# A change to a kernel

A Trainium2 kernel in Tile for eight cores. Each change is traced through the code before it is run; then its result is given, and at the end why.

## The inputs

From the reference program:

~~~python
kernel_name = 'mk_early_fusion_d1_tok_img768_r4_cf69c9'
~~~

The reference program's inputs, by name, type and shape, before any split over the cores:

~~~text
x: bfloat16 [128, 3, 224, 224]
txt: bfloat16 [128, 77, 192]
L0_tok_W: bfloat16 [192, 768]
L0_tok_b: bfloat16 [192]
L0_tok_pos: bfloat16 [1, 196, 192]
L0_attn_theta: bfloat16 [96]
L0_attn_W_combine: bfloat16 [192, 96]
L0_ffn_router_w: bfloat16 [192, 4]
L0_ffn_router_b: bfloat16 [4]
L0_ffn_w1: bfloat16 [4, 192, 192]
L0_ffn_b1: bfloat16 [4, 192]
L0_ffn_w2: bfloat16 [4, 192, 192]
L0_ffn_b2: bfloat16 [4, 192]
~~~

## The kernel

This version passes the check below.

~~~python
import math
import numpy as np
from concourse import bass, mybir
from concourse.libnrt import CoreAddress, get_fabric, logical_to_physical_core_id
BF = mybir.dt.bfloat16
F32 = mybir.dt.float32
I32 = mybir.dt.int32
ALU = mybir.AluOpType
ACTF = mybir.ActivationFunctionType
PE = mybir.EngineType.PE
POOL = mybir.EngineType.Pool
SP = mybir.EngineType.SP
ACT = mybir.EngineType.Activation
NI = 16
GI = 4
NG = NI // GI
NT = 2 * GI + 1
S = 274
SP_ = 278
RO, T0, T1 = 0, 18, 146
TOFF = (T0, T1)
HST = 2 * S
STR = 4 * HST + SP_
BW = STR // 5
RND = 12582912.0
TWO_PI = 6.283185
BIG = 1.0e30
PIECES = [(g_, tuple(range(GI)), 0, NT) for g_ in range(NG - 1)] + [(NG - 1, (0, 1, 2), 0, 6), (NG - 1, (3, 4), 6, NT)]
def input_shard_spec():
    b = ("core_a", "core_b", "hbm")
    return {"x": (b, None, None, None), "txt": (b, None, None)}
def _route(arm):
    tgt = arm.logical - arm.logical % 8
    phys = logical_to_physical_core_id(tgt % 128, arm.node_id_4)
    dst = CoreAddress.from_physical(phys)
    mask = get_fabric().get_dma_mask(arm.pa.rid, int(arm.pa.se_id), dst.rid, int(dst.se_id))
    return dst.pnc, dst.rid, mask
def _arm_of(arm, r):
    base = arm.logical - arm.logical % 8
    return [a for a in (type(arm)(k, n=128) for k in range(128)) if a.logical == base + r][0]
def kernel(tc, ins, outs):
    nc = tc.nc
    out = outs[0]
    x, txt = ins["x"], ins["txt"]
    v, s, g, t = nc.vector, nc.scalar, nc.gpsimd, nc.tensor
    from contextlib import ExitStack
    es = ExitStack()
    with es:
        P = lambda name, bufs, **k: es.enter_context(tc.tile_pool(name=name, bufs=bufs, **k))
        cp = P("const", 1)
        xp = P("xp", 6)
        hp = P("hp", 2)
        vp = P("vp", 2)
        wk = P("wk", 2)
        ep = P("ep", 2)
        fp = P("fp", 1)
        dp = P("dram", 1, space=bass.MemoryType.DRAM)
        pss = P("pss", 2, space=bass.MemoryType.PSUM)
        psm = P("psm", 2, space=bass.MemoryType.PSUM)
        def mtile(shape, dt=F32):
            return psm.tile(shape, dt, name="m", tag="m")
        def stile():
            return pss.tile([128, 3, 512], F32, name="sc", tag="sc")
        rv = [dp.tile([7, len(im), 273, 192], BF, name=f"rv{c}") for c, (gi, im, k0, k1) in enumerate(PIECES)]
        wnat = cp.tile([128, 2, 768], BF, name="wnat")
        W = ins["L0_tok_W"]
        nc.sync.dma_start(out=wnat[:, 0, :], in_=W[0:128, :])
        nc.sync.dma_start(out=wnat[0:64, 1, :], in_=W[128:192, :])
        def inline(name, arr):
            tb = nc.inline_tensor(np.ascontiguousarray(arr.astype(np.float32)))
            tl = cp.tile(list(arr.shape), BF, name=name)
            g.dma_start(out=tl[:], in_=tb[:])
            return tl
        ident = inline("ident", np.eye(128))
        sel = np.zeros((128, GI, 128))
        for b in range(GI):
            for j in range(4):
                for i in range(17):
                    sel[32 * b + i, b, 32 * j + i] = 1
        sel = inline("sel", sel)
        bd = np.zeros((128, 3, 4, 9))
        for j in range(4):
            bd[32 * j:32 * j + 32, :, j, :] = 1
        bd = inline("bd", bd.reshape(128, 108))
        mk = np.zeros((96, 4))
        for p in range(96):
            mk[p, (p // 8) % 4] = 1
        mkr = inline("mkr", np.repeat(mk, 32, axis=1).reshape(96, 4, 32))
        mkt = nc.inline_tensor(np.ascontiguousarray(mk.astype(np.float32)))
        mask4 = cp.tile([96, 4], F32, name="mask4")
        halfpi = cp.tile([128, 1], F32, name="halfpi")
        v.memset(halfpi[:], math.pi / 2)
        xts, hG = {}, {}
        def load_txt(gi):
            hg = hp.tile([128, NT, 192], BF, name="hg", bufs=3)
            g.memset(hg[:, 8, :], 0.0)
            for b in range(GI):
                nc.sync.dma_start(out=hg[32 * b:32 * b + 17, 8, :], in_=txt[gi * GI + b, 60:77, :])
            for b in range(GI):
                nc.sync.dma_start(out=hg[98:128, 2 * b:2 * b + 2, :], in_=txt[gi * GI + b, 0:60, :].rearrange("(p j) d -> p j d", j=2))
            hG[gi] = hg
        def load_img(im):
            xt = xp.tile([96, 3137], BF, name="xt")
            src = x[im].rearrange("c (h p) w -> c p h w", p=16)
            for c in range(3):
                nc.sync.dma_start(out=xt[16 * c:16 * c + 16, 1:3137].rearrange("p (h w) -> p h w", h=14), in_=src[c])
            for c in range(3):
                nc.sync.dma_start(out=xt[48 + 16 * c:64 + 16 * c, 0:3136].rearrange("p (h w) -> p h w", h=14), in_=src[c])
            xts[im] = xt
        load_img(0)
        posb = cp.tile([98, 2, 192], F32, name="posb")
        pos_t = cp.tile([98, 2, 192], BF, name="pos_t")
        nc.sync.dma_start(out=pos_t[:], in_=ins["L0_tok_pos"][0].rearrange("(p j) d -> p j d", j=2))
        b_t = cp.tile([98, 192], BF, name="b_t")
        nc.sync.dma_start(out=b_t[:], in_=ins["L0_tok_b"][None, :].broadcast_to([98, 192]))
        th = cp.tile([128, 96], BF, name="th")
        nc.sync.dma_start(out=th[:], in_=ins["L0_attn_theta"][None, :].broadcast_to([128, 96]))
        load_txt(0)
        nc.sync.dma_start(out=mask4[:], in_=mkt[:])
        for im in range(1, GI):
            load_img(im)
        wcn = cp.tile([128, 2, 96], BF, name="wcn")
        nc.sync.dma_start(out=wcn[:, 0, :], in_=ins["L0_attn_W_combine"][0:128, :])
        nc.sync.dma_start(out=wcn[0:64, 1, :], in_=ins["L0_attn_W_combine"][128:192, :])
        wp = cp.tile([128, 2, 8, 2, 48], BF, name="wp")
        for k, n in ((0, 128), (1, 64)):
            for par in range(2):
                v.tensor_copy(wp[0:n, k, :, par, :], wnat[0:n, k, :].rearrange("h (q m r) -> h r m q", m=8, r=2)[:, par])
        wt = cp.tile([96, 8, 192], BF, name="wt")
        for mh in range(2):
            for k, n, o in ((0, 128, 0), (1, 64, 128)):
                ps = mtile([96, 4, n], BF)
                for m in range(4):
                    t.transpose(ps[:, m, :], wp[0:n, k, 4 * mh + m, :, :].rearrange("h r q -> h (r q)"), ident[0:n, 0:n])
                v.tensor_copy(wt[:, 4 * mh:4 * mh + 4, o:o + n], ps[:])
        v.tensor_tensor(posb[:], pos_t[:], b_t[:, None, :].broadcast_to([98, 2, 192]), op=ALU.add)
        def reduce_turns(u, f, tmp):
            v.tensor_scalar(tmp, u, 0.25, RND, op0=ALU.add, op1=ALU.add)
            v.scalar_tensor_tensor(f, tmp, RND, u, op0=ALU.subtract, op1=ALU.subtract, reverse1=True)
        ct = cp.tile([128, 96], BF, name="ct")
        thu = cp.tile([128, 96], F32, name="thu")
        thw = cp.tile([128, 96], F32, name="thw")
        thf = cp.tile([128, 96], F32, name="thf")
        rwa = cp.tile([128, 4], BF, name="rwa")
        rwb = cp.tile([128, 4], BF, name="rwb")
        rb = cp.tile([128, 4], BF, name="rb")
        w1a = cp.tile([128, 4, 192], BF, name="w1a")
        w1b = cp.tile([128, 4, 192], BF, name="w1b")
        w2c = cp.tile([128, 6, 192], BF, name="w2c")
        b2a = cp.tile([128, 192], BF, name="b2a")
        wcT = cp.tile([96, 192], BF, name="wcT")
        atRs = [cp.tile([128, 96], BF, name=f"atR{i}") for i in range(2)]
        dpads = [cp.tile([128, NT, 128], BF, name=f"dpad{i}") for i in range(2)]
        zps = [cp.tile([128, NT, 256], BF, name=f"zp{i}") for i in range(2)]
        def load_consts():
            w1 = ins["L0_ffn_w1"]
            g.memset(rwb[64:128], 0.0)
            g.memset(w1b[64:128], 0.0)
            g.memset(w1b[64:68], -BIG)
            g.memset(b2a[:], 0.0)
            for i in range(2):
                g.memset(atRs[i][:], 0.0)
                g.memset(dpads[i][:], 0.0)
                g.memset(zps[i][:, :, 192:256], 0.0)
            nc.sync.dma_start(out=rwa[:], in_=ins["L0_ffn_router_w"][0:128, :])
            nc.sync.dma_start(out=rwb[0:64], in_=ins["L0_ffn_router_w"][128:192, :])
            nc.sync.dma_start(out=rb[:], in_=ins["L0_ffn_router_b"][None, :].broadcast_to([128, 4]))
            nc.sync.dma_start(out=w1a[:], in_=w1[:, 0:128, :].rearrange("e k h -> k e h"))
            nc.sync.dma_start(out=w1b[0:64], in_=w1[:, 128:192, :].rearrange("e k h -> k e h"))
            for e in range(4):
                nc.sync.dma_start(out=w1b[64 + e:65 + e, e, :], in_=ins["L0_ffn_b1"][e:e + 1, :])
            nc.sync.dma_start(out=w2c[:], in_=ins["L0_ffn_w2"].rearrange("e h d -> (e h) d").rearrange("(c k) d -> k c d", k=128))
            nc.sync.dma_start(out=b2a[64:68, :], in_=ins["L0_ffn_b2"][:, :])
        def wc_prep():
            ps = mtile([96, 192], BF)
            t.transpose(ps[:, 0:128], wcn[:, 0, :], ident[:])
            t.transpose(ps[:, 128:192], wcn[0:64, 1, :], ident[0:64, 0:64])
            v.tensor_copy(wcT[:], ps[:])
        def bn(st, src, k):
            v.bn_stats(st[:, k, :], src[:, k, :])
        def ln_stats(st, a0, a1):
            n = a1 - a0
            mvt = wk.tile([128, 6, NT], F32, name="mv", tag="mv", bufs=3)
            mean, var, y, a, d, rs = (mvt[:, i, 0:n] for i in range(6))
            st = st[:, a0:a1]
            me, mo = st[:, :, 1], st[:, :, 4]
            v.tensor_tensor(d, me, mo, op=ALU.subtract)
            v.tensor_tensor(var, st[:, :, 2], st[:, :, 5], op=ALU.add)
            v.scalar_tensor_tensor(d, d, 0.25, d, op0=ALU.mult, op1=ALU.mult)
            v.tensor_scalar(var, var, 1.0 / 192, 1e-5, op0=ALU.mult, op1=ALU.add)
            v.tensor_tensor(var, var, d, op=ALU.add)
            v.tensor_tensor(mean, me, mo, op=ALU.add)
            v.tensor_single_scalar(y.bitcast(I32), var.bitcast(I32), 1, op=ALU.logical_shift_right)
            v.tensor_scalar_mul(mean, mean, 0.5)
            v.tensor_scalar(y.bitcast(I32), y.bitcast(I32), -1.0, float(0x5F3759DF), op0=ALU.mult, op1=ALU.add)
            for _ in range(3):
                v.scalar_tensor_tensor(a, y, -0.5, y, op0=ALU.mult, op1=ALU.mult)
                v.tensor_tensor(a, a, var, op=ALU.mult)
                v.scalar_tensor_tensor(y, a, 1.5, y, op0=ALU.add, op1=ALU.mult)
            return mean, y, rs
        VG, ST = {}, {}
        def start_group(gi):
            va = vp.tile([128, NT, 12, 9], BF, name="va")
            g.memset(va[:, :, :, 8:9], 1.0)
            qq = vp.tile([128, NT, 128], BF, name="qq")
            g.memset(qq[:, :, 96:128], 0.0)
            qT = vp.tile([96, GI, SP_], BF, name="qT")
            g.memset(qT[:, :, S:SP_], 0.0)
            qM = vp.tile([96, GI, 4, SP_], BF, name="qM")
            qR = vp.tile([96, GI, 128], BF, name="qR")
            vb = vp.tile([128, GI, 108], BF, name="vb")
            VG[gi] = (va, qq, qT, qM, qR, vb)
            ST[gi] = wk.tile([128, NT, 6], F32, name="sta", tag="sta")
        def embed(im):
            gi, b = im // GI, im % GI
            xt, hg = xts[im], hG[gi]
            ps = mtile([98, 2, 192])
            for j in range(2):
                for m in range(8):
                    c0 = 1 + 2 * m + 16 * j
                    t.matmul(ps[:, j, :], xt[0:96, c0:c0 + 32 * 97 + 1:32], wt[:, m, :], start=(m == 0), stop=(m == 7))
            v.tensor_tensor(hg[0:98, 2 * b:2 * b + 2, :], ps[:], posb[:], op=ALU.add)
            bn(ST[gi], hg, 2 * b)
            bn(ST[gi], hg, 2 * b + 1)
        def ln_cos_a(gi, a0, a1):
            hg = hG[gi]
            mean, y, rs = ln_stats(ST[gi], a0, a1)
            n = a1 - a0
            v.tensor_scalar_mul(rs, y, 1.0 / (2 * math.pi))
            u = wk.tile([128, NT, 96], F32, name="u", bufs=1)
            w = wk.tile([128, NT, 96], F32, name="w", bufs=1)
            for k in range(n):
                v.tensor_scalar(u[:, k, :], hg[:, a0 + k, 0:96], mean[:, k:k + 1], rs[:, k:k + 1], op0=ALU.subtract, op1=ALU.mult)
            f = wk.tile([128, NT, 96], F32, name="f", bufs=1)
            reduce_turns(u[:, 0:n], f[:, 0:n], w[:, 0:n])
            return f
        def ln_cos_b(gi, a0, a1, f):
            n = a1 - a0
            va, qq = VG[gi][:2]
            c = wk.tile([128, NT, 96], BF, name="c", bufs=1)
            s.activation(c[:, 0:n], f[:, 0:n], ACTF.Sin, bias=halfpi[:], scale=TWO_PI)
            v.tensor_tensor(qq[:, a0:a1, 0:96], c[:, 0:n], ct[:, None, :].broadcast_to([128, n, 96]), op=ALU.mult)
            g.tensor_copy(va[:, a0:a1, :, 0:8], qq[:, a0:a1, 0:96].rearrange("p n (h d) -> p n h d", d=8))
        def prep_vb(gi):
            va, vb = VG[gi][0], VG[gi][5]
            ps = mtile([128, GI, 108])
            for b in range(GI):
                t.matmul(ps[:, b, :], sel[:, b, :], va[:, 8, :, :].rearrange("p h d -> p (h d)"), start=True, stop=True, skip_group_check=True)
            v.tensor_tensor(vb[:], ps[:], bd[:, None, :].broadcast_to([128, GI, 108]), op=ALU.mult)
        def prep(gi, b0, n, eng):
            va, qq, qT, qM, qR, vb = VG[gi]
            ps = mtile([128, n, SP_], BF)
            for i in range(n):
                b = b0 + i
                for k, o, w_, idn in ((8, RO, 18, ident[:, 32 * b:32 * b + 18]), (2 * b, T0, 128, ident[:]), (2 * b + 1, T1, 128, ident[:])):
                    t.transpose(ps[:, i, o:o + w_], qq[:, k, :], idn)
            v.tensor_copy(qT[:, b0:b0 + n, 0:S], ps[0:96, :, 0:S])
            eng.tensor_tensor(qR[:, b0:b0 + n].rearrange("p n (j k) -> p n j k", j=4), qT[:, b0:b0 + n, None, 0:32].broadcast_to([96, n, 4, 32]), mkr[:, None].broadcast_to([96, n, 4, 32]), op=ALU.mult)
            for j in range(4):
                eng.tensor_scalar_mul(qM[:, b0:b0 + n, j, :], qT[:, b0:b0 + n], mask4[:, j:j + 1])
        def scores(im, k, E):
            gi, b = im // GI, im % GI
            va, qq, qT, qM, qR, vb = VG[gi]
            sc = stile()
            lo, hi = BW * k, BW * (k + 1)
            segs = []
            for j in range(4):
                for tt in range(2):
                    a0 = HST * j + S * tt
                    segs.append((a0, a0 + S, j, tt))
            segs.append((4 * HST, STR, None, None))
            for a0, a1, j, tt in segs:
                a, e = max(lo, a0), min(hi, a1)
                if a >= e:
                    continue
                for gr in range(3):
                    rows = slice(32 * gr, 32 * gr + 32)
                    if j is None:
                        w_ = qR[rows, b, :]
                    else:
                        w_ = qM[rows, b, j, TOFF[tt]:TOFF[tt] + 128]
                    t.matmul(sc[:, gr, a - lo:e - lo], w_, qT[rows, b, a - a0:e - a0], start=True, stop=True, skip_group_check=True)
            s.activation(E[:, :, lo:hi], sc[:, :, 0:BW], ACTF.Exp, scale=1.0 / math.sqrt(8.0))
        def pv_mm(im, E, pv, si):
            gi, b = im // GI, im % GI
            va, vb = VG[gi][0], VG[gi][5]
            so = (T0, T1, RO)[si]
            for gr in range(3):
                t.matmul(pv[:, si, 36 * gr:36 * gr + 36], E[:, gr, 4 * HST + so:4 * HST + so + 128], vb[:, b, 36 * gr:36 * gr + 36], start=(si == 0 and gr == 0), stop=False, skip_group_check=True)
                for j in range(4):
                    hd = 4 * gr + j
                    for tt in range(2):
                        o = HST * j + S * tt + so
                        t.matmul(pv[:, si, 9 * hd:9 * hd + 9], E[:, gr, o:o + 128], va[:, 2 * b + tt, hd, :], start=False, stop=(si == 2 and gr == 2 and j == 3 and tt == 1), skip_group_check=True)
        def tail_thunks(im, E, h2, atR, st2):
            gi, b = im // GI, im % GI
            box = {}
            def a():
                box["pv"] = mtile([128, 3, 108])
                pv_mm(im, E, box["pv"], 0)
            def a2():
                pv_mm(im, E, box["pv"], 1)
            def a3():
                pv = box["pv"]
                pv_mm(im, E, pv, 2)
                pvh = pv[:].rearrange("p s (h d) -> p s h d", d=9)
                rc = wk.tile([128, 3, 12], F32, name="rc")
                v.reciprocal(rc[:], pvh[:, :, :, 8])
                at = wk.tile([128, 2, 96], BF, name="at")
                v.tensor_tensor(at[:].rearrange("p s (h d) -> p s h d", d=8), pvh[:, 0:2, :, 0:8], rc[:, 0:2, :, None].broadcast_to([128, 2, 12, 8]), op=ALU.mult)
                v.tensor_tensor(atR[32 * b:32 * b + 17].rearrange("p (h d) -> p h d", d=8), pvh[0:17, 2, :, 0:8], rc[0:17, 2, :, None].broadcast_to([17, 12, 8]), op=ALU.mult)
                box["at"] = at
            def c():
                ps = mtile([96, 2, 128], BF)
                for j in range(2):
                    t.transpose(ps[:, j, :], box["at"][:, j, :], ident[:])
                aT = wk.tile([96, 2, 128], BF, name="aT")
                v.tensor_copy(aT[:], ps[:])
                box["aT"] = aT
            def d():
                ps = mtile([128, 2, 192])
                for j in range(2):
                    t.matmul(ps[:, j, :], box["aT"][:, j, :], wcT[:], start=True, stop=True, skip_group_check=True)
                v.tensor_tensor(h2[:, 2 * b:2 * b + 2, :], ps[:], hG[gi][:, 2 * b:2 * b + 2, :], op=ALU.add)
                bn(st2, h2, 2 * b)
                bn(st2, h2, 2 * b + 1)
            return [a, a2, a3, c, d]
        def attn_rem(gi, h2, atR, st2):
            ps = mtile([96, 128], BF)
            t.transpose(ps[:], atR[:], ident[:])
            aT = wk.tile([96, 128], BF, name="aTr")
            v.tensor_copy(aT[:], ps[:])
            ps = mtile([128, 192])
            t.matmul(ps[:], aT[:], wcT[:], start=True, stop=True)
            v.tensor_tensor(h2[:, 8, :], ps[:], hG[gi][:, 8, :], op=ALU.add)
            bn(st2, h2, 8)
        def ffn_thunks(pi, h2, st2):
            gi, ims, a0, a1 = PIECES[pi]
            n = a1 - a0
            z = zps[pi % 2]
            dpad = dpads[pi % 2]
            box = {}
            pre, mid, post = [], [], []
            def p0():
                mean, y, rs = ln_stats(st2, a0, a1)
                for k in range(n):
                    v.tensor_scalar(z[:, k, 0:192], h2[:, a0 + k, :], mean[:, k:k + 1], y[:, k:k + 1], op0=ALU.subtract, op1=ALU.mult)
                hz = fp.tile([128, NT, 192], BF, name="hz", bufs=2)
                g.tensor_tensor(hz[:, 0:n], h2[:, a0:a1], z[:, 0:n, 0:192], op=ALU.add)
                box["hz"] = hz
                box["za"] = fp.tile([128, NT, 128], BF, name="za", bufs=2)
                box["zb"] = fp.tile([128, NT, 128], BF, name="zb", bufs=2)
            pre.append(p0)
            def ptr(k0, m, which):
                def f():
                    ps = mtile([128, 8, 128], BF)
                    for k in range(m):
                        t.transpose(ps[:, k, :], z[:, k0 + k, 128 * which:128 * which + 128], ident[:])
                    dst = box["zb"] if which else box["za"]
                    v.tensor_copy(dst[:, k0:k0 + m, :], ps[:, 0:m, :])
                return f
            for which in range(2):
                for k0 in range(0, n, 5):
                    pre.append(ptr(k0, min(5, n - k0), which))
            def router():
                za, zb = box["za"], box["zb"]
                lp = mtile([128, NT, 4])
                for k in range(n):
                    t.matmul(lp[:, k, :], za[:, k, :], rwa[:], start=True, stop=False, skip_group_check=True)
                    t.matmul(lp[:, k, :], zb[:, k, :], rwb[:], start=False, stop=True, skip_group_check=True)
                lgt = fp.tile([128, NT, 4], F32, name="lg")
                lg = lgt[:, 0:n]
                v.tensor_tensor(lg, lp[:, 0:n], rb[:, None, :].broadcast_to([128, n, 4]), op=ALU.add)
                mx = fp.tile([128, NT], F32, name="mx")
                v.tensor_reduce(mx[:, 0:n], lg, axis=mybir.AxisListType.X, op=ALU.max)
                get = fp.tile([128, NT, 4], F32, name="ge")
                ge = get[:, 0:n]
                v.tensor_tensor(ge, lg, mx[:, 0:n, None].broadcast_to([128, n, 4]), op=ALU.is_ge)
                v.tensor_copy(dpad[:, 0:n, 64:65], ge[:, :, 0:1])
                for e in range(1, 4):
                    v.tensor_tensor(dpad[:, 0:n, 64 + e:65 + e], ge[:, :, e - 1:e], ge[:, :, e:e + 1], op=ALU.is_lt)
                    if e < 3:
                        v.tensor_tensor(ge[:, :, e:e + 1], ge[:, :, e - 1:e], ge[:, :, e:e + 1], op=ALU.max)
            pre.append(router)
            def onehot(k0, m):
                def f():
                    ps = mtile([128, 8, 128], BF)
                    for k in range(m):
                        t.transpose(ps[:, k, :], dpad[:, k0 + k, :], ident[:])
                    v.tensor_copy(box["zb"][64:68, k0:k0 + m, :], ps[64:68, 0:m, :])
                return f
            for k0 in range(0, n, 5):
                pre.append(onehot(k0, min(5, n - k0)))
            w1af = w1a[:].rearrange("p e h -> p (e h)")
            w1bf = w1b[:].rearrange("p e h -> p (e h)")
            def f1(c):
                def f():
                    if c == 0:
                        box["gT"] = fp.tile([128, 6, NT * 128], BF, name="gT")
                    zaf = box["za"][:].rearrange("p n k -> p (n k)")
                    zbf = box["zb"][:].rearrange("p n k -> p (n k)")
                    sc = stile()
                    scf = sc[:].rearrange("p a b -> p (a b)")
                    N = 128 * n
                    for zf, wf, st_ in ((zaf, w1af, True), (zbf, w1bf, False)):
                        for o in range(0, N, 512):
                            e = min(o + 512, N)
                            t.matmul(scf[:, o:e], wf[:, 128 * c:128 * c + 128], zf[:, o:e], start=st_, stop=not st_, skip_group_check=True)
                    s.activation(box["gT"][:, c, 0:N], scf[:, 0:N], ACTF.Gelu)
                return f
            for c in range(6):
                mid.append(f1(c))
            def f2(k0, m):
                def f():
                    if k0 == 0:
                        box["og"] = fp.tile([128, NT, 192], BF, name="og", bufs=2)
                    gT, og = box["gT"], box["og"]
                    ps = mtile([128, 2, 192])
                    for k in range(m):
                        for c in range(6):
                            t.matmul(ps[:, k, :], gT[:, c, 128 * (k0 + k):128 * (k0 + k) + 128], w2c[:, c, :], start=(c == 0), stop=False, skip_group_check=True)
                        t.matmul(ps[:, k, :], box["zb"][:, k0 + k, :], b2a[:], start=False, stop=True, skip_group_check=True)
                    v.tensor_tensor(og[:, k0:k0 + m, :], ps[:, 0:m, :], box["hz"][:, k0:k0 + m, :], op=ALU.add)
                return f
            for k0 in range(0, n, 2):
                post.append(f2(k0, min(2, n - k0)))
            post.append(lambda: send(pi, box["og"]))
            return pre, mid, post
        es.enter_context(tc.manual_schedule(engines={mybir.EngineType.Activation}))
        cc = es.enter_context(tc.collective(replica_groups=[list(range(8))], shared_outs=[r[:] for r in rv], sems=len(PIECES)))
        state = {"entry": True}
        def send(pi, og):
            gi, ims, a0, a1 = PIECES[pi]
            ni = len(ims)
            nmain = a1 - a0 - (1 if a1 == NT else 0)
            rem = a1 == NT
            for arm in tc.SwitchCoreId([POOL, SP], n=128):
                r = arm.logical % 8
                if r == 0:
                    if pi == 0:
                        cc.wait_entry_barrier(synchronizes=[rv[0][:]])
                    parts = [(out, GI * gi)]
                    kw = None
                    put = lambda d, s_: nc.sync.dma_start(out=d, in_=s_)
                    base = lambda b: out[GI * gi + b]
                else:
                    pid, rid, mask = _route(arm)
                    kw = dict(remote_sem=cc.sems[pi], pid=pid, routing_id=rid, dma_engine_mask=mask)
                    put = lambda d, s_: cc.remote_dma(d, s_, **kw)
                b0 = a0 // 2
                nb = nmain // 2
                if r == 0:
                    dm = out[GI * gi + b0:GI * gi + b0 + nb, 0:256, :]
                else:
                    dm = rv[pi][r - 1][0:nb, 0:256, :]
                put(dm.rearrange("b (p j) d -> p b j d", j=2), og[:, 0:nmain, :].rearrange("p (b j) d -> p b j d", j=2))
                if rem:
                    for b in range(GI):
                        if r == 0:
                            dr = out[GI * gi + b, 256:273, :]
                        elif nb == GI:
                            dr = rv[pi][r - 1][b, 256:273, :]
                        else:
                            dr = rv[pi][r - 1][nb, 17 * b:17 * b + 17, :]
                        put(dr, og[32 * b:32 * b + 17, nmain, :])
        def recv(pi):
            gi, ims, a0, a1 = PIECES[pi]
            rem = a1 == NT
            nb = (a1 - a0) // 2
            for arm in tc.SwitchCoreId([POOL, SP], n=128):
                if arm.logical % 8 != 0:
                    continue
                tot = 0
                for q in range(1, 8):
                    tot += bin(_route(_arm_of(arm, q))[2]).count("1")
                cc.wait_inc(cc.sems[pi], tot * (1 + (GI if rem else 0)), acquire=[rv[pi][:]])
                for q in range(7):
                    i0 = (q + 1) * NI + GI * gi
                    if nb == GI:
                        nc.sync.dma_start(out=out[i0:i0 + GI].rearrange("b (p j) d -> (b p) (j d)", p=91), in_=rv[pi][q].rearrange("b (p j) d -> (b p) (j d)", p=91))
                        continue
                    nc.sync.dma_start(out=out[i0 + a0 // 2:i0 + a0 // 2 + nb, 0:256, :], in_=rv[pi][q][0:nb, 0:256, :])
                    if rem:
                        nc.sync.dma_start(out=out[i0:i0 + GI, 256:273, :], in_=rv[pi][q][nb, 0:17 * GI, :].rearrange("(b r) d -> b r d", b=GI))
        start_group(0)
        bn(ST[0], hG[0], 8)
        v.tensor_scalar_mul(thu[:], th[:], 1.0 / (2 * math.pi))
        reduce_turns(thu[:], thf[:], thw[:])
        s.activation(ct[:], thf[:], ACTF.Sin, bias=halfpi[:], scale=TWO_PI)
        f = ln_cos_a(0, 8, 9)
        ln_cos_b(0, 8, 9, f)
        prep_vb(0)
        embed(0)
        f = ln_cos_a(0, 0, 2)
        ln_cos_b(0, 0, 2, f)
        prep(0, 0, 1, v)
        load_consts()
        wc_prep()
        def ahead(gi):
            box = {}
            pre = []
            def st():
                start_group(gi)
                bn(ST[gi], hG[gi], 8)
            pre.append(st)
            for b in range(GI):
                pre.append(lambda b=b: embed(gi * GI + b))
            pre.append(lambda: box.__setitem__("f", ln_cos_a(gi, 0, NT)))
            mid = [lambda: ln_cos_b(gi, 0, NT, box["f"])]
            post = [lambda: prep_vb(gi), lambda: prep(gi, 0, 2, g), lambda: prep(gi, 2, 2, g)]
            return pre, mid, post
        def spread(units, bg):
            n = len(units)
            for i, u in enumerate(units):
                with tc.high_priority():
                    u()
                for th_ in bg[len(bg) * i // n:len(bg) * (i + 1) // n]:
                    th_()
        prev_tail = []
        pend_ffn = None
        for gi in range(NG):
            h2 = hp.tile([128, NT, 192], BF, name="h2")
            st2 = wk.tile([128, NT, 6], F32, name="stb", tag="stb")
            atR = atRs[gi % 2]
            slots = [[], [], [], []]
            mid = []
            if gi + 1 < NG:
                def ld(gi=gi):
                    load_txt(gi + 1)
                    for im in range(GI * (gi + 1), GI * (gi + 2)):
                        load_img(im)
                ld()
            if gi == 0:
                def first():
                    for b in range(1, GI):
                        embed(b)
                    f = ln_cos_a(0, 2, 8)
                    return f
                first_f = {}
            fpre = fmid = fpost = []
            if pend_ffn is not None:
                fpre, fmid, fpost = pend_ffn
            apre = amid = apost = []
            if gi + 1 < NG:
                apre, amid, apost = ahead(gi + 1)
            for b in range(GI):
                im = gi * GI + b
                E = ep.tile([128, 3, STR], BF, name="E")
                units = [lambda k=k, E=E, im=im: scores(im, k, E) for k in range(5)]
                bg = list(prev_tail)
                if gi == 0 and b == 0:
                    bg += [lambda bb=bb: embed(bb) for bb in range(1, GI)]
                    bg += [lambda: first_f.__setitem__("f", ln_cos_a(0, 2, 8))]
                if gi > 0:
                    q = (len(fpre) + 1) // 2
                    if b == 0:
                        bg += fpre[:q]
                    if b == 1:
                        bg += fpre[q:]
                if gi + 1 < NG:
                    if b == 0 and gi > 0:
                        bg += apre[:2]
                    if b == 1:
                        bg += apre[2:4] if gi > 0 else apre[:4]
                    if b == 2:
                        bg += apre[4:]
                if b == 3:
                    bg += fpost + apost
                spread(units, bg)
                prev_tail = tail_thunks(im, E, h2, atR, st2)
                if b == 3:
                    prev_tail.append(lambda gi=gi, h2=h2, atR=atR, st2=st2: attn_rem(gi, h2, atR, st2))
                if gi == 0 and b == 0:
                    ln_cos_b(0, 2, 8, first_f["f"])
                    prep(0, 1, 1, v)
                    prep(0, 2, 2, v)
                if b == 2:
                    for u in fmid:
                        u()
                    for u in amid:
                        u()
                if b == 3 and gi > 0:
                    pass
            if gi + 1 < NG:
                pend_ffn = ffn_thunks(gi, h2, st2)
            if gi == NG - 1:
                pre, midA, postA = ffn_thunks(NG - 1, h2, st2)
                preB, midB, postB = ffn_thunks(NG, h2, st2)
                for th_ in pre + prev_tail + midA + preB + postA + midB + postB:
                    th_()
        for pi in range(len(PIECES)):
            recv(pi)
~~~

## The check

Each version is built for the chip and then run in the instruction-level simulator with its race detector on. The run must end, and the outputs must be finite and agree with the reference within bounds. A version can fail by a data race, a semaphore race, a deadlock, NaN or inf, wrong values, a read of memory that it has not written, or a refusal by the build. The simulator fills memory that was never written with NaN and refuses most reads of bytes that still belong to an earlier tile. Tile gives a tile its slot at its first write; tiles of one tag take their slots in the order in which the code first writes them, while other ready work may be reordered; a deadlock over slots is found when the kernel is built.

## Change 1, to the kernel above

~~~diff
--- before.py
+++ after.py
@@ -107,6 +107,11 @@
             for c in range(3):
                 nc.sync.dma_start(out=xt[48 + 16 * c:64 + 16 * c, 0:3136].rearrange("p (h w) -> p h w", h=14), in_=src[c])
             xts[im] = xt
+        warm = cp.tile([128, 512], BF, name="warm")
+        v.memset(warm[:], 0.0)
+        wps = mtile([128, 512])
+        for _ in range(12):
+            t.matmul(wps[:], warm[:, 0:128], warm[:], start=True, stop=True)
         load_img(0)
         posb = cp.tile([98, 2, 192], F32, name="posb")
         pos_t = cp.tile([98, 2, 192], BF, name="pos_t")
@@ -193,7 +198,7 @@
             v.tensor_single_scalar(y.bitcast(I32), var.bitcast(I32), 1, op=ALU.logical_shift_right)
             v.tensor_scalar_mul(mean, mean, 0.5)
             v.tensor_scalar(y.bitcast(I32), y.bitcast(I32), -1.0, float(0x5F3759DF), op0=ALU.mult, op1=ALU.add)
-            for _ in range(3):
+            for _ in range(2):
                 v.scalar_tensor_tensor(a, y, -0.5, y, op0=ALU.mult, op1=ALU.mult)
                 v.tensor_tensor(a, a, var, op=ALU.mult)
                 v.scalar_tensor_tensor(y, a, 1.5, y, op0=ALU.add, op1=ALU.mult)
@@ -426,7 +431,7 @@
                 post.append(f2(k0, min(2, n - k0)))
             post.append(lambda: send(pi, box["og"]))
             return pre, mid, post
-        es.enter_context(tc.manual_schedule(engines={mybir.EngineType.Activation}))
+        es.enter_context(tc.manual_schedule(engines={mybir.EngineType.Activation, PE}))
         cc = es.enter_context(tc.collective(replica_groups=[list(range(8))], shared_outs=[r[:] for r in rv], sems=len(PIECES)))
         state = {"entry": True}
         def send(pi, og):
@@ -489,104 +494,114 @@
         s.activation(ct[:], thf[:], ACTF.Sin, bias=halfpi[:], scale=TWO_PI)
         f = ln_cos_a(0, 8, 9)
         ln_cos_b(0, 8, 9, f)
-        prep_vb(0)
         embed(0)
         f = ln_cos_a(0, 0, 2)
         ln_cos_b(0, 0, 2, f)
+        embed(1)
+        prep_vb(0)
         prep(0, 0, 1, v)
         load_consts()
         wc_prep()
+        fbox = {}
         def ahead(gi):
-            box = {}
-            pre = []
             def st():
                 start_group(gi)
                 bn(ST[gi], hG[gi], 8)
-            pre.append(st)
-            for b in range(GI):
-                pre.append(lambda b=b: embed(gi * GI + b))
-            pre.append(lambda: box.__setitem__("f", ln_cos_a(gi, 0, NT)))
-            mid = [lambda: ln_cos_b(gi, 0, NT, box["f"])]
+                embed(gi * GI)
+            emb = [st] + [lambda b=b: embed(gi * GI + b) for b in range(1, GI)]
+            lna = lambda: fbox.__setitem__(gi, ln_cos_a(gi, 0, NT))
+            mid = [lambda: ln_cos_b(gi, 0, NT, fbox[gi])]
             post = [lambda: prep_vb(gi), lambda: prep(gi, 0, 2, g), lambda: prep(gi, 2, 2, g)]
-            return pre, mid, post
-        def spread(units, bg):
+            return emb, lna, mid, post
+        def weave(a, b):
+            r, n, m = [], len(a), len(b)
+            ia = ib = 0
+            while ia < n or ib < m:
+                if ib >= m or (ia < n and ia * m <= ib * n):
+                    r.append(a[ia])
+                    ia += 1
+                else:
+                    r.append(b[ib])
+                    ib += 1
+            return r
+        def spread(units, bg, lead=1):
             n = len(units)
-            for i, u in enumerate(units):
-                with tc.high_priority():
-                    u()
-                for th_ in bg[len(bg) * i // n:len(bg) * (i + 1) // n]:
+            for u in units[:lead]:
+                u()
+            rest = units[lead:]
+            m = len(rest) + 1
+            for i in range(m):
+                for th_ in bg[len(bg) * i // m:len(bg) * (i + 1) // m]:
                     th_()
+                if i < len(rest):
+                    rest[i]()
         prev_tail = []
         pend_ffn = None
         for gi in range(NG):
             h2 = hp.tile([128, NT, 192], BF, name="h2")
             st2 = wk.tile([128, NT, 6], F32, name="stb", tag="stb")
             atR = atRs[gi % 2]
-            slots = [[], [], [], []]
-            mid = []
-            if gi + 1 < NG:
-                def ld(gi=gi):
-                    load_txt(gi + 1)
-                    for im in range(GI * (gi + 1), GI * (gi + 2)):
-                        load_img(im)
-                ld()
-            if gi == 0:
-                def first():
-                    for b in range(1, GI):
-                        embed(b)
-                    f = ln_cos_a(0, 2, 8)
-                    return f
-                first_f = {}
+            last = gi == NG - 1
+            if not last:
+                load_txt(gi + 1)
+                for im in range(GI * (gi + 1), GI * (gi + 2)):
+                    load_img(im)
             fpre = fmid = fpost = []
             if pend_ffn is not None:
                 fpre, fmid, fpost = pend_ffn
-            apre = amid = apost = []
-            if gi + 1 < NG:
-                apre, amid, apost = ahead(gi + 1)
+            emb, lna, amid, apost = [], None, [], []
+            if not last:
+                emb, lna, amid, apost = ahead(gi + 1)
+            if last:
+                preA, midA, postA = ffn_thunks(NG - 1, h2, st2)
+                preB, midB, postB = ffn_thunks(NG, h2, st2)
             for b in range(GI):
                 im = gi * GI + b
                 E = ep.tile([128, 3, STR], BF, name="E")
                 units = [lambda k=k, E=E, im=im: scores(im, k, E) for k in range(5)]
-                bg = list(prev_tail)
-                if gi == 0 and b == 0:
-                    bg += [lambda bb=bb: embed(bb) for bb in range(1, GI)]
-                    bg += [lambda: first_f.__setitem__("f", ln_cos_a(0, 2, 8))]
-                if gi > 0:
-                    q = (len(fpre) + 1) // 2
-                    if b == 0:
-                        bg += fpre[:q]
-                    if b == 1:
-                        bg += fpre[q:]
-                if gi + 1 < NG:
-                    if b == 0 and gi > 0:
-                        bg += apre[:2]
-                    if b == 1:
-                        bg += apre[2:4] if gi > 0 else apre[:4]
-                    if b == 2:
-                        bg += apre[4:]
+                bg = []
+                if b == 0:
+                    if gi == 0:
+                        bg = [lambda: fbox.__setitem__("b", ln_cos_a(0, 2, 4)), lambda: embed(2), lambda: embed(3)]
+                    else:
+                        bg = emb[:2] + fpre[:1]
+                if b == 1:
+                    if gi == 0:
+                        bg = [lambda: fbox.__setitem__("c", ln_cos_a(0, 4, 8))] + emb[:2]
+                    else:
+                        bg = weave(fpre[1:], emb[2:])
+                if b == 2:
+                    if gi == 0:
+                        bg = emb[2:] + [lna]
+                    else:
+                        bg = fpre[len(fpre):]
+                        if lna:
+                            bg = [lna]
                 if b == 3:
-                    bg += fpost + apost
-                spread(units, bg)
+                    bg = weave(fpost, apost)
+                    if last:
+                        bg = weave(fpost, preA)
+                spread(units, weave(prev_tail, bg))
                 prev_tail = tail_thunks(im, E, h2, atR, st2)
                 if b == 3:
                     prev_tail.append(lambda gi=gi, h2=h2, atR=atR, st2=st2: attn_rem(gi, h2, atR, st2))
                 if gi == 0 and b == 0:
-                    ln_cos_b(0, 2, 8, first_f["f"])
+                    ln_cos_b(0, 2, 4, fbox["b"])
                     prep(0, 1, 1, v)
+                if gi == 0 and b == 1:
+                    ln_cos_b(0, 4, 8, fbox["c"])
                     prep(0, 2, 2, v)
                 if b == 2:
-                    for u in fmid:
+                    for u in weave(fmid, prev_tail) if fmid else []:
                         u()
+                    if fmid:
+                        prev_tail = []
                     for u in amid:
                         u()
-                if b == 3 and gi > 0:
-                    pass
-            if gi + 1 < NG:
+            if not last:
                 pend_ffn = ffn_thunks(gi, h2, st2)
-            if gi == NG - 1:
-                pre, midA, postA = ffn_thunks(NG - 1, h2, st2)
-                preB, midB, postB = ffn_thunks(NG, h2, st2)
-                for th_ in pre + prev_tail + midA + preB + postA + midB + postB:
+            else:
+                for th_ in weave(prev_tail, midA) + weave(preB, postA) + midB + postB:
                     th_()
         for pi in range(len(PIECES)):
             recv(pi)
~~~

### Trace

1. Hunks in order.
   - Load section: new `warm` (SBUF, 1024 B per partition) and `wps` (one "m" PSUM slot), with 12 matmuls.
   - `ln_stats`: the Newton loop goes from 3 rounds to 2.
   - `manual_schedule`: PE joins Activation, so PE runs as written.
   - Prologue: `embed(1)` and `prep_vb(0)` move.
   - `ahead`: split into `emb`, `lna`, `mid`, `post`, with `fbox` for the `f` tiles.
   - New `weave`; `spread` loses `high_priority`.
   - Main loop: tail, FFN and next-group work are merged by `weave`; group 0 takes its layer norm in two parts; the last group starts piece 3 early.

2. Does `warm` fit? The total is within 5 KiB of the limit, so add in bytes, each tile padded to 32.
   - const: 36096 + 1024 = 37120. xp: 6 × 6304 = 37824. hp: 10368 + 6912 = 17280. vp: 2 × 17280 = 34560.
   - wk: 16288. ep: 2 × 14848 = 29696. fp: 37248.
   - Sum: 210016. The Trainium skill's SBUF page leaves about 208 KiB usable, 212992 bytes. It fits with about 2,800 to spare.
   - PSUM is 2 × 3 + 2 × 1 = 8 banks, unchanged.

3. Warm matmuls: `v.memset(warm[:], 0.0)` writes the operand first. The output [128, 512] F32 is 2048 B, one bank. Each has `start=True, stop=True`, and nobody reads `wps`. Its slot is released after the twelfth. Legal.

4. Two Newton rounds: the magic seed is off by at most about 3.4%. One round leaves about 0.17%, a second about 5e-6, far below bf16 rounding.

5. Group 0 prologue. `ln_cos_a(0, 0, 2)` follows `embed(0)`. `embed(1)` now precedes `ln_cos_a(0, 2, 4)` in b=0; `embed(2)` and `embed(3)` are in b=0, before `ln_cos_a(0, 4, 8)` in b=1. `prep(0, 1, 1, v)` comes after b=0 and `prep(0, 2, 2, v)` after b=1, each before the `scores` of those images. Of `va`, `prep_vb(0)` needs only `va[:, 8]`, written by `ln_cos_b(0, 8, 9, f)` and, its ones column, by `start_group(0)`. `f` has `bufs=1`, and every `ln_cos_a` is followed by its `ln_cos_b` before the next `ln_cos_a`. This order holds.

6. PE in written order and the two "m" slots: can a long-lived `pv` starve the rest? `pv` lives from `a` to `a3` in one slot. Any thunk placed between that takes an "m" tile, such as `embed` or `ptr`, takes the other slot and frees it by a vector read that needs no later PE work. No cycle appears there.

7. `va` of group gi+1 takes the slot of group gi-1 (vp has 2). At gi=1, `st` comes after `a` but before `a2` and `a3`, which still read group 0's `va`. The memset `g.memset(va[:, :, :, 8:9], 1.0)` waits for them, and the other PE work between (`embed` and a score unit) does not read the new `va`. So PE reaches `a3` and the slot frees.

8. Does the weave keep producers ahead of consumers? Run gi=1, b=0.
   - `prev_tail` was set at gi=0, b=3: `[a, a2, a3, c, d]` plus the appended `attn_rem`, n=6.
   - `bg = emb[:2] + fpre[:1]` is `[st, embed(9), p0]`, m=3, where `p0` belongs to `ffn_thunks(0, h2, st2)`.
   - Rule: take from a if `ia * m <= ib * n`.
   - (0,0): 0<=0, `a`. (1,0): 3<=0 fails, `st`. (1,1): 3<=6, `a2`. (2,1): 6<=6, `a3`. (3,1): 9<=6 fails, `embed(9)`. (3,2): 9<=12, `c`. (4,2): 12<=12, `d`. (5,2): 15<=12 fails, `p0`. (5,3): `attn_rem`.
   - `spread` keeps this order and only inserts score units.
   So `p0` is traced before `attn_rem`.

9. What does `p0` need? `PIECES[0]` is `(0, (0,1,2,3), 0, 9)`, so n=9. `ln_stats(st2, 0, 9)` reads `st2[:, 8]`, and the loop to k=8 reads `h2[:, 8, :]`; so does the Pool add into `hz`. The only writers of column 8 are in `attn_rem`: `v.tensor_tensor(h2[:, 8, :], ...)` and `bn(st2, h2, 8)`. Tile tracks dependencies from traced accesses, so a read traced first gets no edge from a later write; the later write instead waits for the read. Does an earlier tile supply values? This is group 0's `h2` and "stb", the first use of each slot, and columns 0 to 7 alone were written by `d`. Column 8 is memory no instruction has written, on every schedule.

10. A correction to step 8: group 0's images are 0 to 3, and at gi=1 `ahead(2)` embeds images 8 and 9, so `st` embeds 8 and the next entry embeds 9, as labelled. The order stands. At gi=3, `emb` is empty and m=1: after `a`, (1,0) gives 1<=0 false, so `p0` runs second, before even `d` of image 3, which is worse.

11. Remaining places. The last group: `preA` reads chunks 0 to 5 of `h2`; image 2's tail is emptied in `weave(fmid, prev_tail)` at b=2, ahead of it. `preB` comes after all of `weave(prev_tail, midA)`, so `attn_rem` precedes it there. `z` alternates by piece, and `za`, `zb`, `hz` have two slots; piece 4's take those of piece 2, released by `fpost`. Nothing earlier fails.

12. Weighing: space, numbers, slots and PE order close. The early `p0` is certain on every schedule: remainder column 8 of `h2` and `st2` is read before any write, with NaN fill behind it. That NaN would spread through `z`, so E is the next name for the same fault, but the first thing met is the unwritten read in `ln_stats`. The forecast is failure by G.

Verdict before the run: it reads memory that it has not written, or goes out of bounds (chance of passing: 3 in 100).

### Result

The version read memory that it had not written, or went out of bounds.

~~~text
concourse.bass_interp.WorkerFailure: Worker process crashed during simulation: 1 (exit code 1), 2 (exit code 1), 3 (exit code 1), 4 (exit code 1), 5 (exit code 1), 6 (exit code 1), 7 (exit code 1), 8 (exit code 1)
Worker 1 raised RuntimeError: Attempt to read data for sbuf tensor stb_417 (id: 62) accessed memory that's partially uninitialized
(The other workers' errors are in this exception's `raised`, and on stderr.)
~~~

## Trying a fix

Steps 8 to 10 found this fault: `stb_417` is likely `st2`, tag "stb", whose column 8 `p0` reads in `ln_stats` before `attn_rem` writes it. The repair must place `p0` after the whole `prev_tail` of `b == 0`, also where group 3 has no `emb`.

~~~diff
--- before.py
+++ after.py
@@ -565,10 +565,10 @@
                         bg = [lambda: fbox.__setitem__("b", ln_cos_a(0, 2, 4)), lambda: embed(2), lambda: embed(3)]
                     else:
-                        bg = emb[:2] + fpre[:1]
+                        bg = emb[:2]
                 if b == 1:
                     if gi == 0:
                         bg = [lambda: fbox.__setitem__("c", ln_cos_a(0, 4, 8))] + emb[:2]
                     else:
-                        bg = weave(fpre[1:], emb[2:])
+                        bg = weave(fpre, emb[2:])
                 if b == 2:
                     if gi == 0:
~~~

The `b == 0` spread now runs every tail thunk and `attn_rem` before `p0` is traced at `b == 1`, so all nine columns are written. `weave` keeps `p0` ahead of `ptr` and `router`, and `fmid` still follows at `b == 2`. No tile is added. The risk left is a hidden slot deadlock from the written PE order or from the early `st`, whose `va` memset waits for `a3`; the recount shows no cycle there. Chance of passing: 85 in 100.

The patched version passed the check.

The run confirms that tracing `p0` at `b == 1`, behind the whole tail and `attn_rem`, ends the unwritten read, and that no deadlock or second fault shows; the patched version was not run on a chip. The patch cures the fault. Appending `fpre[:1]` after the woven list of `b == 0` would be another place.

## Why change 1 failed

Tile takes dependencies from the accesses in traced order, as step 9 uses: a read traced before its writer gets no edge from it. Before the change `bg = list(prev_tail)` came first and `bg += fpre[:q]` after it, so in groups 1 to 3 the `attn_rem` of the group before preceded the `p0` that reads its column 8. In the last group piece 3's `p0` did come before `attn_rem`, but it reads only columns 0 to 5, and piece 4's came after it.

By the code a chip would be harmed (not run): `p0` would normalise remainder rows from leftover SBUF bytes, and nothing recomputes them.

The trace in hindsight. The forecast was right, for the right cause. Steps 8 and 9 decided it and hold: the first ran `weave` with 6 and 3 thunks, the second tied column 8 to `attn_rem`. The `d` that step 10 names at gi=3 is that of image 11, which is image 3 only when counted within group 2. The failing result came from the simulation, so the build had accepted the version and the space doubt of step 2 closes. The order at gi=3 was not reached by that message, but the patched version ran through all four groups and passed, which also supports the slot and PE order of steps 6 and 7.

To carry over. When thunk lists that were concatenated become interleaved, run the interleaving with the real lengths and check that each thunk that reads any part of a tile still follows the thunks that write that part.
